# A change to a kernel

A Trainium2 kernel in raw Bass. Each change is traced through the code before it is run; then its result is given, and at the end why.

## The inputs

From the reference program:

~~~python
kernel_name = 'mk_gnn_preln_d1_gnn_r32_d316df'
_drawn_inputs = setup_inputs
def setup_inputs(seed: int=0):
    np.random.seed(seed)
    _w = jnp.asarray
    def _rec_inputs():
        import jax
        import jax.numpy as jnp
        _gk = jax.random.key(seed)
        x = -0.0009044 + 1 * jax.random.normal(jax.random.fold_in(_gk, 1), (3125, 16), jnp.float32)
        src = jax.random.randint(jax.random.fold_in(_gk, 2), (100000,), 0, 3125, jnp.int32)
        dst = jnp.minimum((3125 * jax.random.uniform(jax.random.fold_in(_gk, 3), (100000,)) ** 2.0).astype(jnp.int32), 99999)
        _o = jnp.argsort(dst, stable=True)
        src = src[_o]
        dst = dst[_o]
        edge_attr_8 = 0.000398945 + 1.00003 * jax.random.normal(jax.random.fold_in(_gk, 11), (100000, 8), jnp.float32)
        return (x, src, dst, edge_attr_8)
    x, src, dst, edge_attr_8 = _rec_inputs()
    def _L0_gnn_setup():
        import jax, jax.numpy as jnp
        import numpy as np
        N_NODES = 3125
        N_EDGES = 25000
        IN_C = 16
        OUT_C = 16
        EDGE_DIM = 8
        HIDDEN = 64
        def _layernorm(h, w, b, eps=1e-05):
            mu = jnp.mean(h, axis=-1, keepdims=True)
            var = jnp.mean(jnp.square(h - mu), axis=-1, keepdims=True)
            return (h - mu) * jax.lax.rsqrt(var + eps) * w + b
        key = jax.random.key(seed)
        ks = jax.random.split(key, 12)
        x = jax.random.normal(ks[0], (N_NODES, IN_C), dtype=jnp.float32)
        edge_index = jax.random.randint(ks[1], (2, N_EDGES), 0, N_NODES, dtype=jnp.int64)
        edge_attr = jax.random.normal(ks[2], (N_EDGES, EDGE_DIM), dtype=jnp.float32)
        s1 = 1.0 / np.sqrt(EDGE_DIM)
        s2 = 1.0 / np.sqrt(HIDDEN)
        s3 = 1.0 / np.sqrt(IN_C)
        W1 = jax.random.uniform(ks[3], (EDGE_DIM, HIDDEN), jnp.float32, -s1, s1)
        b1 = jax.random.uniform(ks[4], (HIDDEN,), jnp.float32, -s1, s1)
        W2 = jax.random.uniform(ks[5], (HIDDEN, OUT_C * IN_C), jnp.float32, -s2, s2)
        b2 = jax.random.uniform(ks[6], (OUT_C * IN_C,), jnp.float32, -s2, s2)
        root = jax.random.uniform(ks[7], (IN_C, OUT_C), jnp.float32, -s3, s3)
        bias = jnp.zeros((OUT_C,), jnp.float32)
        ln_w = jnp.ones((OUT_C,), jnp.float32)
        ln_b = jnp.zeros((OUT_C,), jnp.float32)
        return {'x': x, 'edge_index': edge_index, 'edge_attr': edge_attr, 'W1': W1, 'b1': b1, 'W2': W2, 'b2': b2, 'root': root, 'bias': bias, 'ln_w': ln_w, 'ln_b': ln_b}
    _L0_gnn_all = _L0_gnn_setup()
    _L0_gnn_in = {k: v for k, v in _L0_gnn_all.items() if k in ('W1', 'b1', 'W2', 'b2', 'root', 'bias', 'ln_w', 'ln_b')}
    del _L0_gnn_all
    return {'x': x, 'src': src, 'dst': dst, 'edge_attr_8': edge_attr_8, 'L0_gnn_W1': _L0_gnn_in['W1'], 'L0_gnn_b1': _L0_gnn_in['b1'], 'L0_gnn_W2': _L0_gnn_in['W2'], 'L0_gnn_b2': _L0_gnn_in['b2'], 'L0_gnn_root': _L0_gnn_in['root'], 'L0_gnn_bias': _L0_gnn_in['bias'], 'L0_gnn_ln_w': _L0_gnn_in['ln_w'], 'L0_gnn_ln_b': _L0_gnn_in['ln_b']}
def setup_inputs(seed=0):
    import zlib
    import numpy as np
    out = dict(_drawn_inputs(seed))
    spreads = {'L0_gnn_bias': (0.0, 0.1), 'L0_gnn_ln_w': (1.0, 0.2), 'L0_gnn_ln_b': (0.0, 0.1)}
    factors = {}
    for name, (base, spread) in spreads.items():
        noise = np.random.default_rng([zlib.crc32(name.encode()), seed]).standard_normal(out[name].shape)
        drawn = base * np.exp(spread * noise) if base else spread * noise
        out[name] = jnp.asarray(drawn.astype(out[name].dtype))
    for name, factor in factors.items():
        out[name] = (out[name] * factor).astype(out[name].dtype)
    return out
~~~

## The kernel

This version passes the check below.

~~~python
import concourse.bass as bass
from concourse import mybir
from contextlib import ExitStack
P = 128
N_NODES = 3125
N_EDGES = 100000
C = 16
ED = 8
HID = 64
HALVES = P // HID
TILES = 4
GE = TILES * P
HE = GE // HALVES
NG = -(-N_EDGES // GE)
WINS = -(-N_NODES // P)
SUMS = WINS * P
PAD_DST = SUMS
PE_TILE = TILES - 1
PAIR = 2
BUFS = 6
PAIRS = BUFS // PAIR
AHEAD = 4
SPAN = 32
MC = 2 * C + 1
BANK = 512
LOW = 256
CHUNKS = LOW // P
HIGHS = -(-N_NODES // LOW)
SCALE = 2.0 ** 13
FLOOR = -8.0
EPS = 1e-5
def gnn_layer(nc, x, edge_t, edge_src, edge_dst, pick_src, dst_rows, w1, b1, w2, b2, root, rows,
              x_table, span_table, out):
    fp32, i32, fp16, u8 = mybir.dt.float32, mybir.dt.int32, mybir.dt.float16, mybir.dt.uint8
    ALU, ACT, AX = mybir.AluOpType, mybir.ActivationFunctionType, mybir.AxisListType
    ROWS2 = NG // 2
    FULL = N_NODES // P
    REST = N_NODES - FULL * P
    KC = P // C
    CH = -(-WINS // KC)
    EROWS = 1 + HALVES * ED
    AC = C + 1
    with ExitStack() as ctx:
        def sb(name, shape, dt=fp32):
            return ctx.enter_context(nc.sbuf_tensor(name, shape, dt))
        def ps(name, shape):
            return ctx.enter_context(nc.psum_tensor(name, shape, fp32))
        def sem(name):
            return ctx.enter_context(nc.semaphore(name))
        x_in = sb("x_in", [P, WINS, C])
        xh = sb("xh", [P, WINS, C])
        xh_b = sb("xh_b", [P, WINS, C])
        sq = sb("sq", [P, WINS, C])
        cen = sb("cen", [P, WINS, C])
        root_part = sb("root_part", [P, WINS, C])
        stat = sb("stat", [P, 3, WINS])
        one = sb("one", [P, 1])
        eps = sb("eps", [P, 1])
        warm = sb("warm", [P, 1])
        row_params = sb("row_params", [P, 3, C])
        ident = sb("ident", [P, P])
        root_diag = sb("root_diag", [P, P])
        close = sb("close", [MC, AC])
        xT = sb("xT", [P, CH, P])
        node_i = sb("node_i", [P, SUMS], i32)
        dst_sb = sb("dst_sb", [ROWS2, 2, GE], i32)
        span_f = sb("span_f", [ROWS2, 2, 2], i32)
        span_w = sb("span_w", [ROWS2, 2, 2], i32)
        spans = sb("spans", [1, NG * 2], i32)
        w1_diag = sb("w1_diag", [P, P])
        w2_diag = sb("w2_diag", [P, HALVES * C * C])
        xh_scaled = sb("xh_scaled", [P, WINS, C])
        pick_hi = sb("pick_hi", [P, CHUNKS, C, HIGHS], fp16)
        pick_lo = sb("pick_lo", [P, CHUNKS, C, HIGHS], fp16)
        lower_f = sb("lower_f", [HIGHS, C, HIGHS])
        lower = sb("lower", [HIGHS, C, HIGHS], fp16)
        minus_i = sb("minus_i", [P, CHUNKS], i32)
        minus = sb("minus", [P, CHUNKS])
        tiny = sb("tiny", [P, 1])
        ea = [sb(f"ea{i}", [P, HE]) for i in range(BUFS)]
        src_ix = [sb(f"src_ix{i}", [P, TILES], i32) for i in range(BUFS)]
        dst_ix = [sb(f"dst_ix{i}", [P, TILES], i32) for i in range(BUFS)]
        mx = [sb(f"mx{i}", [P, TILES, MC]) for i in range(BUFS)]
        pick_ix = [sb(f"pick_ix{i}", [P, PAIR * P], i32) for i in range(PAIRS)]
        low_away = sb("low_away", [P, CHUNKS, PAIR * P], fp16)
        high_away = sb("high_away", [HIGHS, PAIR * P], fp16)
        low_hot = [sb(f"low_hot{i}", [P, CHUNKS, PAIR * P], fp16) for i in range(PAIRS)]
        high_hot = [sb(f"high_hot{i}", [HIGHS, PAIR * P], fp16) for i in range(PAIRS)]
        hT = [sb(f"hT{i}", [P, HE]) for i in range(2)]
        prod = [sb(f"prod{i}", [P, TILES, C, C]) for i in range(2)]
        onehot = [sb(f"onehot{i}", [P, TILES, SPAN]) for i in range(BUFS)]
        onehot_x = sb("onehot_x", [P, TILES, SPAN])
        acc = sb("acc", [MC, SUMS])
        sums = [ps(f"sums{i}", [P, BANK]) for i in range(2)]
        hps = ps("hps", [P, BANK])
        picked = ps("picked", [P, BANK])
        we = [ps(f"we{i}", [P, TILES, C * C]) for i in range(2)]
        pT = we[0][:, 0:2, :].rearrange("p t c -> p (t c)")
        closed = we[1][:, 0:2, :].rearrange("p t c -> p (t c)")[:, 0:WINS * AC]
        s_x = sem("s_x")
        s_par = sem("s_par")
        s_w = sem("s_w")
        s_dst = sem("s_dst")
        s_one = sem("s_one")
        s_fill = sem("s_fill")
        s_ones = sem("s_ones")
        s_warm = sem("s_warm")
        s_eaz = sem("s_eaz")
        s_eaf = sem("s_eaf")
        s_iota = sem("s_iota")
        s_id0 = sem("s_id0")
        s_id = sem("s_id")
        s_low = sem("s_low")
        s_byte = sem("s_byte")
        s_minus = sem("s_minus")
        s_dz = sem("s_dz")
        s_diag = sem("s_diag")
        s_close0 = sem("s_close0")
        s_close = sem("s_close")
        s_v = sem("s_v")
        s_var = sem("s_var")
        s_sd = sem("s_sd")
        s_xh = sem("s_xh")
        s_table = sem("s_table")
        s_tables = sem("s_tables")
        s_xT = sem("s_xT")
        s_xTc = sem("s_xTc")
        s_root = sem("s_root")
        s_rootc = sem("s_rootc")
        s_spanw = sem("s_spanw")
        s_spand = sem("s_spand")
        s_span = sem("s_span")
        s_ea = [sem(f"s_ea{i}") for i in range(BUFS)]
        s_src = [sem(f"s_src{i}") for i in range(BUFS)]
        s_dst_ix = [sem(f"s_dst_ix{i}") for i in range(BUFS)]
        s_gath = [sem(f"s_gath{i}") for i in range(BUFS)]
        s_pix = [sem(f"s_pix{i}") for i in range(PAIRS)]
        s_away = sem("s_away")
        s_hots = sem("s_hots")
        s_pick = sem("s_pick")
        s_sel = sem("s_sel")
        s_hps = sem("s_hps")
        s_h = sem("s_h")
        s_we = sem("s_we")
        s_prod = sem("s_prod")
        s_msg = sem("s_msg")
        s_oh = sem("s_oh")
        s_sum = sem("s_sum")
        s_ohx = sem("s_ohx")
        s_sumx = sem("s_sumx")
        s_acc = sem("s_acc")
        s_all = sem("s_all")
        s_closed = sem("s_closed")
        s_pre = sem("s_pre")
        s_act = sem("s_act")
        s_fin = sem("s_fin")
        s_out = sem("s_out")
        block = ctx.enter_context(nc.Block())
        ROUNDS = NG // BUFS
        def ahead(n, b, early, k, m):
            new = early + m if early is not None and early + m < BUFS else None
            return n + m, (b + m) % BUFS, new, k + (b + m) // BUFS
        def loop_groups(eng, step):
            for n in range(BUFS):
                step(n, n, n, 1)
            with eng.Fori(1, ROUNDS) as it:
                for b in range(BUFS):
                    step(it * BUFS + b, b, None, it + 1)
            for n in range(ROUNDS * BUFS, NG):
                step(n, n % BUFS, None, n // BUFS + 1)
        def groups_left(n):
            return NG - 1 - n if isinstance(n, int) else NG
        def first_node(eng, n):
            return eng.value_load(spans[0:1, bass.ds(2 * n, 1)], min_val=0, max_val=N_NODES - 1)
        def further_spans(eng, n):
            return eng.value_load(spans[0:1, bass.ds(2 * n + 1, 1)], min_val=0, max_val=N_NODES // SPAN)
        @block.sync
        def _(sp):
            sp.dma_start(x_in[:, :, :], x.rearrange("(w p) c -> p w c", p=P)).then_inc(s_x, 16)
            def load(n, b, early, k):
                if early is None:
                    sp.wait_ge(s_hps, n - BUFS + 1)
                sp.dma_start(ea[b][1:EROWS, :], edge_t[bass.ds(n, 1), :, :].rearrange("a f e -> (a f) e")).then_inc(s_ea[b], 16)
                if early is None:
                    sp.wait_ge(s_gath[b], 16 * PE_TILE * (k - 1))
                sp.dma_start(src_ix[b][:, :], edge_src[bass.ds(n, 1), :, :].rearrange("a p t -> (a p) t")).then_inc(s_src[b], 16)
                if early is None:
                    sp.wait_ge(s_msg, n - BUFS + 2)
                sp.dma_start(dst_ix[b][:, :], edge_dst[bass.ds(n, 1), :, :].rearrange("a p t -> (a p) t")).then_inc(s_dst_ix[b], 16)
                if b % PAIR == 0:
                    q = b // PAIR
                    if early is None:
                        sp.wait_ge(s_hots, (k - 2) * PAIRS + (q + 1))
                    sp.dma_start(pick_ix[q][:, :], pick_src[bass.ds((k - 1) * PAIRS + q, 1), :]
                                 .to_broadcast([P, PAIR * P])).then_inc(s_pix[q], 16)
            sp.wait_ge(s_eaz, BUFS)
            load(0, 0, 0, 1)
            load(1, 1, 1, 1)
            sp.wait_ge(s_xh, 1)
            sp.dma_start(x_table.rearrange("(w p) c -> p w c", p=P), xh[:, :, :]).then_inc(s_table, 16)
            load(2, 2, 2, 1)
            sp.wait_ge(s_spanw, 1)
            sp.dma_start(span_table.rearrange("(r k) -> r k", k=4), span_w[:, :, :].rearrange("r a b -> r (a b)")).then_inc(s_spand, 16)
            sp.wait_ge(s_spand, 16)
            sp.dma_start(spans[:, :], span_table.rearrange("(a k) -> a k", a=1)).then_inc(s_span, 16)
            for n in range(3, BUFS):
                load(n, n, n, 1)
            with sp.Fori(1, ROUNDS) as it:
                for b in range(BUFS):
                    load(it * BUFS + b, b, None, it + 1)
            for n in range(ROUNDS * BUFS, NG):
                load(n, n % BUFS, None, n // BUFS + 1)
            sp.wait_ge(s_table, 16)
            sp.wait_ge(s_fin, 1)
            sp.dma_start(out[0:FULL * P, :].rearrange("(w p) c -> p w c", p=P), cen[:, 0:FULL, :]).then_inc(s_out, 16)
            sp.dma_start(out[FULL * P:N_NODES, :], cen[0:REST, FULL, :]).then_inc(s_out, 16)
            sp.wait_ge(s_out, 32)
        @block.gpsimd
        def _(pool):
            for b in range(BUFS):
                nc.gpsimd.memset(ea[b][:, :], 0.0).then_inc(s_eaz, 1)
            nc.gpsimd.memset(root_diag[:, :], 0.0).then_inc(s_dz, 1)
            nc.gpsimd.memset(ident[:, :], 0.0).then_inc(s_id0, 1)
            nc.gpsimd.memset(lower_f[:, :, :], FLOOR).then_inc(s_id0, 1)
            nc.gpsimd.iota(minus_i[:, :], pattern=[[-P, CHUNKS]], base=0, channel_multiplier=-1).then_inc(s_byte, 1)
            pool.wait_ge(s_eaz, BUFS)
            for b in range(BUFS):
                nc.gpsimd.memset(ea[b][0:1, :], 1.0).then_inc(s_eaf, 1)
            pool.wait_ge(s_id0, 2)
            nc.gpsimd.affine_select(out=ident[:, :], in_=ident[:, :], compare_op=ALU.not_equal, fill=1.0,
                                    base=0, pattern=[[-1, P]], channel_multiplier=1).then_inc(s_id, 1)
            nc.gpsimd.affine_select(out=lower_f[:, :, :], in_=lower_f[:, :, :], compare_op=ALU.not_equal, fill=0.0,
                                    base=0, pattern=[[0, C], [-1, HIGHS]], channel_multiplier=1).then_inc(s_low, 1)
            nc.gpsimd.iota(node_i[:, :], pattern=[[1, SUMS]], base=0, channel_multiplier=0).then_inc(s_iota, 1)
            added = pool.alloc_register("groups_added")
            pool.reg_mov(added, 3)
            pool.wait_ge(s_table, 16)
            def gather(n, b, early, k):
                if early is None and not isinstance(n, int):
                    so_far = pool.snap(added, min_val=1, max_val=NG)
                    filled = pool.snap(16 * k)
                    pool.wait_ge(s_src[b], filled)
                    pool.wait_ge(s_pick, so_far)
                    pool.reg_add(added, added, 1)
                else:
                    pool.wait_ge(s_src[b], 16 * k)
                    if early is None:
                        pool.wait_ge(s_pick, n - BUFS + 3)
                for t in range(PE_TILE):
                    pool.indirect_dma_start(
                        out=mx[b][:, t, C + 1:MC], out_offset=None, in_=x_table,
                        in_offset=bass.IndirectOffsetOnAxis(ap=src_ix[b][:, t:t + 1], axis=0)).then_inc(s_gath[b], 16)
            loop_groups(pool, gather)
        @block.scalar
        def _(act):
            act.dma_start(dst_sb[:, :, :], dst_rows.rearrange("(r h) e -> r h e", h=2)).then_inc(s_dst, 16)
            act.wait_ge(s_one, 3)
            nc.scalar.activation(warm[:, 0:1], one[:, :], ACT.Sqrt).then_inc(s_warm, 1)
            act.wait_ge(s_var, 1)
            nc.scalar.activation(stat[:, 1, :], stat[:, 0, :], ACT.Sqrt, scale=1.0 / C, bias=eps[:, :]).then_inc(s_sd, 1)
            act.wait_ge(s_fill, 2)
            for h in range(HALVES):
                act.dma_start(w1_diag[1 + h * ED:1 + (h + 1) * ED, h * HID:(h + 1) * HID], w1).then_inc(s_w, 16)
                act.dma_start(w1_diag[0:1, h * HID:(h + 1) * HID], b1).then_inc(s_w, 16)
                act.dma_start(w2_diag[h * HID:(h + 1) * HID, h * C * C:(h + 1) * C * C], w2).then_inc(s_w, 16)
            act.wait_ge(s_dz, 1)
            for k in range(KC):
                act.dma_start(root_diag[k * C:(k + 1) * C, k * C:(k + 1) * C], root).then_inc(s_diag, 16)
            act.dma_start(row_params[:, :, :], rows).then_inc(s_par, 16)
            act.wait_ge(s_close0, 1)
            act.dma_start(close[AC:MC, 0:C], b2).then_inc(s_close, 16)
            act.wait_ge(s_minus, 1)
            def pick_hots(n, b, early, k):
                q = b // PAIR
                act.wait_ge(s_pix[q], 16 * k)
                if early is None or early >= PAIR:
                    act.wait_ge(s_hots, (k - 1) * PAIRS + q)
                byte = pick_ix[q][:, :].bitcast(u8).rearrange("p (e k) -> p k e", k=4)
                for c in range(CHUNKS):
                    nc.scalar.activation(low_away[:, c, :], byte[:, 0, :], ACT.Abs, bias=minus[:, c:c + 1])
                nc.scalar.activation(high_away[:, :], byte[0:HIGHS, 1, :], ACT.Abs, bias=minus[0:HIGHS, 0:1]).then_inc(s_away, 1)
                if early is None:
                    act.wait_ge(s_pick, n - BUFS + PAIR)
                act.wait_ge(s_away, (k - 1) * PAIRS + (q + 1))
                nc.scalar.activation(low_hot[q][:, :, :], low_away[:, :, :], ACT.Relu, bias=tiny[:, :], scale=-1.0 / SCALE)
                nc.scalar.activation(high_hot[q][:, :], high_away[:, :], ACT.Relu, bias=one[0:HIGHS, :],
                                     scale=-1.0).then_inc(s_hots, 1)
            def hidden(n, b, early, k):
                act.wait_ge(s_hps, n + 1)
                if early is None or early >= 2:
                    act.wait_ge(s_we, n - 1)
                nc.scalar.activation(hT[b % 2][:, :], hps[:, 0:HE], ACT.Silu).then_inc(s_h, 1)
            def step(n, b, early, k):
                if groups_left(n) >= 1:
                    hidden(*ahead(n, b, early, k, 1))
                if b % PAIR == 0 and groups_left(n) >= AHEAD:
                    pick_hots(*ahead(n, b, early, k, AHEAD))
            for n in range(0, AHEAD, PAIR):
                pick_hots(n, n, n, 1)
            hidden(0, 0, 0, 1)
            loop_groups(act, step)
            act.wait_ge(s_warm, 1)
            nc.scalar.activation(warm[:, 0:1], one[:, :], ACT.Sqrt).then_inc(s_warm, 1)
            act.wait_ge(s_var, 2)
            nc.scalar.activation(stat[:, 1, :], stat[:, 0, :], ACT.Sqrt, scale=1.0 / C, bias=eps[:, :]).then_inc(s_sd, 1)
            act.wait_ge(s_warm, 2)
            nc.scalar.activation(warm[:, 0:1], one[:, :], ACT.Silu).then_inc(s_warm, 1)
            act.wait_ge(s_pre, 1)
            nc.scalar.activation(sq[:, :, :], cen[:, :, :], ACT.Silu).then_inc(s_act, 1)
        @block.tensor
        def _(pe):
            pe.wait_ge(s_xh, 1)
            pe.wait_ge(s_id, 1)
            flat = xh[:, :, :].rearrange("p w c -> p (w c)")
            for k in range(CH):
                cols = min(P, WINS * C - k * P)
                nc.tensor.transpose(pT[0:cols, k * P:(k + 1) * P], flat[:, k * P:k * P + cols],
                                    ident[:, :]).then_inc(s_xT, 1)
            pe.wait_ge(s_xTc, 1)
            pe.wait_ge(s_diag, 16 * KC)
            for k in range(CH):
                cols = min(P, WINS * C - k * P)
                nc.tensor.matmul(pT[:, k * P:k * P + cols], xT[0:cols, k, :], root_diag[0:cols, 0:cols],
                                 start=True, stop=True).then_inc(s_root, 1)
            def hidden(n, b, early, k):
                pe.wait_ge(s_ea[b], 16 * k)
                if early is None or early >= 1:
                    pe.wait_ge(s_h, n)
                nc.tensor.matmul(hps[:, 0:HE], w1_diag[:, :], ea[b][:, :], start=True, stop=True).then_inc(s_hps, 1)
            def edge_matrices(n, b, early, k):
                pe.wait_ge(s_h, n + 1)
                if early is None or early >= 2:
                    pe.wait_ge(s_prod, n - 1)
                for j in range(TILES // HALVES):
                    last = nc.tensor.matmul(we[b % 2][:, HALVES * j:HALVES * (j + 1), :], hT[b % 2][:, j * P:(j + 1) * P],
                                            w2_diag[:, :], start=True, stop=True)
                last.then_inc(s_we, 1)
            def pick(n, b, early, k):
                q, at = b // PAIR, (b % PAIR) * P
                if b % PAIR == 0:
                    pe.wait_ge(s_hots, (k - 1) * PAIRS + (q + 1))
                if early is None or early >= 1:
                    pe.wait_ge(s_sel, n)
                to = picked[:, 0:C * HIGHS]
                for c in range(CHUNKS):
                    for part in (pick_hi, pick_lo):
                        nc.tensor.matmul(to, low_hot[q][:, c, at:at + P], part[:, c, :, :],
                                         start=(c == 0 and part is pick_hi), stop=False)
                nc.tensor.matmul(to, high_hot[q][:, at:at + P], lower[:, :, :], start=False, stop=True).then_inc(s_pick, 1)
            def sum_span(hot, b):
                for t in range(TILES):
                    last = nc.tensor.matmul(sums[b % 2][0:MC, 0:SPAN], mx[b][:, t, :], hot[:, t, :],
                                            start=(t == 0), stop=(t == TILES - 1))
                return last
            def scatter(n, b):
                more = further_spans(pe, n)
                pe.wait_ge(s_oh, n + 1)
                pe.wait_ge(s_msg, n + 1)
                sum_span(onehot[b], b).then_inc(s_sum, 1)
                with pe.If(more):
                    with pe.Fori(0, more):
                        pe.reg_add(done, done, 1)
                        pe.wait_ge(s_ohx, pe.snap(done, min_val=1, max_val=NG * N_NODES))
                        sum_span(onehot_x, b).then_inc(s_sumx, 1)
            pe.wait_ge(s_w, 16 * 3 * HALVES)
            pe.wait_ge(s_eaf, BUFS)
            done = pe.alloc_register("further_done")
            pe.reg_mov(done, 0)
            hidden(0, 0, 0, 1)
            pe.wait_ge(s_tables, 3)
            pick(0, 0, 0, 1)
            pe.wait_ge(s_rootc, 1)
            edge_matrices(0, 0, 0, 1)
            hidden(1, 1, 1, 1)
            pick(1, 1, 1, 1)
            pe.wait_ge(s_ones, BUFS)
            pe.wait_ge(s_span, 16)
            def step(n, b, early, k):
                left = groups_left(n)
                if left >= 1:
                    edge_matrices(*ahead(n, b, early, k, 1))
                if left >= 2:
                    hidden(*ahead(n, b, early, k, 2))
                scatter(n, b)
                if left >= 2:
                    pick(*ahead(n, b, early, k, 2))
            loop_groups(pe, step)
            pe.wait_ge(s_all, 1)
            pe.wait_ge(s_close, 16)
            for w in range(WINS):
                last = nc.tensor.matmul(closed[:, w * AC:(w + 1) * AC], acc[:, w * P:(w + 1) * P], close[:, :],
                                        start=True, stop=True)
            last.then_inc(s_closed, 1)
        @block.vector
        def _(dve):
            chain = [0]
            def link(ins):
                chain[0] += 1
                ins.then_inc(s_v, 1)
                dve.wait_ge(s_v, chain[0])
            def wide(ap, k=C):
                return ap.rearrange("p (w a) -> p w a", a=1).to_broadcast([P, WINS, k])
            def param(k):
                return row_params[:, k:k + 1, :].to_broadcast([P, WINS, C])
            def norm(dst, src, nth):
                link(nc.vector.tensor_reduce(stat[:, 0, :], src, axis=AX.X, op=ALU.add))
                link(nc.vector.scalar_tensor_tensor(dst, wide(stat[:, 0, :]), -1.0 / C, src, ALU.mult, ALU.add))
                link(nc.vector.tensor_tensor(sq[:, :, :], dst, dst, ALU.mult))
                nc.vector.tensor_reduce(stat[:, 0, :], sq[:, :, :], axis=AX.X, op=ALU.add).then_inc(s_var, 1)
                dve.wait_ge(s_sd, nth)
                link(nc.vector.reciprocal(stat[:, 2, :], stat[:, 1, :]))
            nc.vector.memset(one[:, :], 1.0).then_inc(s_one, 1)
            nc.vector.memset(eps[:, :], EPS).then_inc(s_one, 1)
            nc.vector.memset(tiny[:, :], 1.0 / SCALE).then_inc(s_one, 1)
            nc.vector.memset(w1_diag[:, :], 0.0).then_inc(s_fill, 1)
            nc.vector.memset(w2_diag[:, :], 0.0).then_inc(s_fill, 1)
            for b in range(BUFS):
                nc.vector.memset(mx[b][:, :, C:C + 1], 1.0).then_inc(s_ones, 1)
            dve.wait_ge(s_x, 16)
            norm(cen[:, :, :], x_in[:, :, :], 1)
            nc.vector.scalar_tensor_tensor(xh[:, :, :], cen[:, :, :], 0.0, wide(stat[:, 2, :]),
                                           ALU.max, ALU.mult).then_inc(s_xh, 1)
            dve.wait_ge(s_dst, 16)
            nc.vector.tensor_reduce(span_f[:, :, 0], dst_sb[:, :, :], axis=AX.X, op=ALU.min)
            link(nc.vector.tensor_reduce(span_f[:, :, 1], dst_sb[:, :, :], axis=AX.X, op=ALU.max))
            nc.vector.tensor_copy(span_w[:, :, 0], span_f[:, :, 0])
            link(nc.vector.scalar_tensor_tensor(span_f[:, :, 1], span_f[:, :, 1], float(N_NODES - 1), span_f[:, :, 0],
                                                ALU.min, ALU.subtract))
            nc.vector.tensor_scalar(span_w[:, :, 1], span_f[:, :, 1], SPAN.bit_length() - 1, None,
                                    ALU.arith_shift_right).then_inc(s_spanw, 1)
            dve.wait_ge(s_byte, 1)
            nc.vector.tensor_copy(minus[:, :], minus_i[:, :]).then_inc(s_minus, 1)
            dve.wait_ge(s_xh, 1)
            link(nc.vector.tensor_scalar(xh_scaled[:, :, :], xh[:, :, :], SCALE, None, ALU.mult))
            nc.vector.memset(pick_hi[:, :, :, :], 0.0)
            link(nc.vector.memset(pick_lo[:, :, :, :], 0.0))
            for c in range(CHUNKS):
                n_high = len(range(c, WINS, CHUNKS))
                of = xh_scaled[:, c:WINS:CHUNKS, :].rearrange("p w c -> p c w")
                link(nc.vector.tensor_copy(pick_hi[:, c, :, 0:n_high], of))
                nc.vector.tensor_tensor(pick_lo[:, c, :, 0:n_high], of, pick_hi[:, c, :, 0:n_high],
                                        ALU.subtract).then_inc(s_tables, 1)
            dve.wait_ge(s_low, 1)
            nc.vector.tensor_copy(lower[:, :, :], lower_f[:, :, :]).then_inc(s_tables, 1)
            dve.wait_ge(s_id, 1)
            nc.vector.tensor_copy(close[:, :], ident[0:MC, 0:AC]).then_inc(s_close0, 1)
            full = (WINS * C) // P
            rest = WINS * C - full * P
            dve.wait_ge(s_xT, CH)
            nc.vector.tensor_copy(xT[:, 0:full, :], pT[:, 0:full * P].rearrange("p (k n) -> p k n", n=P))
            nc.vector.tensor_copy(xT[0:rest, full, :], pT[0:rest, full * P:(full + 1) * P]).then_inc(s_xTc, 1)
            nc.vector.memset(acc[:, :], 0.0).then_inc(s_acc, 1)
            dve.wait_ge(s_root, CH)
            dve.wait_ge(s_par, 16)
            nc.vector.tensor_tensor(root_part[:, :, :], pT[:, 0:WINS * C].rearrange("p (w c) -> p w c", c=C), param(0),
                                    ALU.add).then_inc(s_rootc, 1)
            link(nc.vector.tensor_tensor(xh_b[:, :, :], xh[:, :, :], param(2), ALU.add))
            def select(n, b, early, k):
                dve.wait_ge(s_pick, n + 1)
                nc.vector.tensor_reduce(mx[b][:, PE_TILE, C + 1:MC],
                                        picked[:, 0:C * HIGHS].rearrange("p (c h) -> p c h", h=HIGHS),
                                        axis=AX.X, op=ALU.max).then_inc(s_sel, 1)
            def span_hots(hot, b, node):
                nodes = node_i[:, bass.ds(node, SPAN)].rearrange("p (a j) -> p a j", a=1).to_broadcast([P, TILES, SPAN])
                dst = dst_ix[b][:, :].rearrange("p (t a) -> p t a", a=1).to_broadcast([P, TILES, SPAN])
                return nc.vector.tensor_tensor(hot[:, :, :], nodes, dst, ALU.is_equal)
            def one_hots(n, b, early, k):
                node = first_node(dve, n)
                dve.wait_ge(s_dst_ix[b], 16 * k)
                if early is None:
                    dve.wait_ge(s_sum, n - BUFS + 1)
                span_hots(onehot[b], b, node).then_inc(s_oh, 1)
            def fold(b, node, summed, count):
                writes = dve.snap(written, min_val=1, max_val=NG * N_NODES)
                dve.wait_ge(summed, count)
                dve.wait_ge(s_acc, writes)
                nc.vector.tensor_tensor(acc[:, bass.ds(node, SPAN)], sums[b % 2][0:MC, 0:SPAN], acc[:, bass.ds(node, SPAN)],
                                        ALU.add).then_inc(s_acc, 1)
                dve.reg_add(written, written, 1)
            def collect(n, b):
                node = first_node(dve, n)
                more = further_spans(dve, n)
                fold(b, node, s_sum, n + 1)
                with dve.If(more):
                    dve.reg_mov(start, node)
                    with dve.Fori(0, more):
                        dve.reg_add(start, start, SPAN)
                        at = dve.snap(start, min_val=0, max_val=N_NODES - 1)
                        span_hots(onehot_x, b, at).then_inc(s_ohx, 1)
                        dve.reg_add(further, further, 1)
                        fold(b, at, s_sumx, dve.snap(further, min_val=1, max_val=NG * N_NODES))
            written = dve.alloc_register("acc_written")
            dve.reg_mov(written, 1)
            start = dve.alloc_register("span_start")
            further = dve.alloc_register("further_begun")
            dve.reg_mov(further, 0)
            dve.wait_ge(s_iota, 1)
            dve.wait_ge(s_span, 16)
            one_hots(0, 0, 0, 1)
            select(0, 0, 0, 1)
            def step(n, b, early, k):
                left = groups_left(n)
                dve.wait_ge(s_gath[b], 16 * PE_TILE * k)
                dve.wait_ge(s_sel, n + 1)
                dve.wait_ge(s_we, n + 1)
                xs = mx[b][:, :, C + 1:MC].rearrange("p t (a c) -> p t a c", a=1).to_broadcast([P, TILES, C, C])
                nc.vector.tensor_tensor(prod[b % 2][:, :, :, :], we[b % 2][:, :, :].rearrange("p t (o i) -> p t o i", i=C),
                                        xs, ALU.mult).then_inc(s_prod, 1)
                if left >= 1:
                    one_hots(*ahead(n, b, early, k, 1))
                if not (isinstance(n, int) and n == 0):
                    collect(n - 1, (b - 1) % BUFS)
                dve.wait_ge(s_prod, n + 1)
                nc.vector.tensor_reduce(mx[b][:, :, 0:C], prod[b % 2][:, :, :, :], axis=AX.X, op=ALU.add).then_inc(s_msg, 1)
                if left >= 1:
                    select(*ahead(n, b, early, k, 1))
            loop_groups(dve, step)
            collect(NG - 1, (NG - 1) % BUFS)
            dve.drain().then_inc(s_all, 1)
            dve.wait_ge(s_closed, 1)
            by_node = closed.rearrange("p (w c) -> p w c", c=AC)
            link(nc.vector.tensor_scalar(stat[:, 0, :], by_node[:, :, C], 1.0, None, ALU.max))
            link(nc.vector.reciprocal(stat[:, 2, :], stat[:, 0, :]))
            link(nc.vector.tensor_tensor(cen[:, :, :], by_node[:, :, 0:C], wide(stat[:, 2, :]), ALU.mult))
            link(nc.vector.tensor_tensor(root_part[:, :, :], cen[:, :, :], root_part[:, :, :], ALU.add))
            norm(cen[:, :, :], root_part[:, :, :], 2)
            link(nc.vector.tensor_tensor(cen[:, :, :], cen[:, :, :], wide(stat[:, 2, :]), ALU.mult))
            link(nc.vector.tensor_tensor(cen[:, :, :], cen[:, :, :], param(1), ALU.mult))
            nc.vector.tensor_tensor(cen[:, :, :], cen[:, :, :], xh_b[:, :, :], ALU.add).then_inc(s_pre, 1)
            dve.wait_ge(s_act, 1)
            nc.vector.tensor_tensor(cen[:, :, :], sq[:, :, :], x_in[:, :, :], ALU.add).then_inc(s_fin, 1)
def kernel(x, src, dst, edge_attr_8, L0_gnn_W1, L0_gnn_b1, L0_gnn_W2, L0_gnn_b2, L0_gnn_root, L0_gnn_bias,
           L0_gnn_ln_w, L0_gnn_ln_b):
    import numpy as np
    import concourse.bacc as bacc
    from concourse.bass_utils import run_bass_kernel_spmd as run
    pad = NG * GE - N_EDGES
    src_p = np.pad(np.asarray(src), (0, pad)).reshape(NG, TILES, P)
    dst_p = np.pad(np.asarray(dst), (0, pad), constant_values=PAD_DST).reshape(NG, TILES, P)
    ea_p = np.pad(np.asarray(edge_attr_8), ((0, pad), (0, 0))).reshape(NG, TILES // HALVES, HALVES, P, ED)
    arrays = {
        "x": np.pad(np.asarray(x), ((0, WINS * P - N_NODES), (0, 0))),
        "edge_t": ea_p.transpose(0, 2, 4, 1, 3).reshape(NG, HALVES * ED, HE),
        "edge_src": src_p.transpose(0, 2, 1),
        "edge_dst": dst_p.transpose(0, 2, 1),
        "pick_src": src_p[:, PE_TILE].reshape(NG // PAIR, PAIR * P),
        "dst_rows": dst_p.reshape(NG, GE),
        "w1": np.asarray(L0_gnn_W1),
        "b1": np.asarray(L0_gnn_b1)[None, :],
        "w2": np.asarray(L0_gnn_W2).reshape(HID, C, C).transpose(0, 2, 1).reshape(HID, C * C),
        "b2": np.asarray(L0_gnn_b2).reshape(C, C),
        "root": np.asarray(L0_gnn_root),
        "rows": np.broadcast_to(np.stack([np.asarray(L0_gnn_bias), np.asarray(L0_gnn_ln_w), np.asarray(L0_gnn_ln_b)]),
                                (P, 3, C)),
    }
    arrays = {k: np.ascontiguousarray(v) for k, v in arrays.items()}
    nc = bacc.Bacc("TRN2", target_bir_lowering=False, num_devices=1)
    aps = {k: nc.dram_tensor(k, v.shape, mybir.dt.from_np(v.dtype), kind="ExternalInput").ap() for k, v in arrays.items()}
    x_table = nc.dram_tensor("x_table", (WINS * P, C), mybir.dt.float32, kind="Internal").ap()
    span_table = nc.dram_tensor("span_table", (NG * 2,), mybir.dt.int32, kind="Internal").ap()
    out = nc.dram_tensor("out", (N_NODES, C), mybir.dt.float32, kind="ExternalOutput").ap()
    gnn_layer(nc, x_table=x_table, span_table=span_table, out=out, **aps)
    return run(nc, [arrays], core_ids=[0]).results[0]["out"]
~~~

## The check

Each version is built for the chip and then run in the instruction-level simulator with its race detector on. The run must end, and the outputs must be finite and agree with the reference within bounds. A version can fail by a data race, a semaphore race, a deadlock, NaN or inf, wrong values, a read of memory that it has not written, or a refusal by the build. The simulator fills memory that was never written with NaN and refuses most reads of bytes that still belong to an earlier tile.

## Change 1, to the kernel above

~~~diff
--- before.py
+++ after.py
@@ -33,7 +33,7 @@
               x_table, span_table, out):
     fp32, i32, fp16, u8 = mybir.dt.float32, mybir.dt.int32, mybir.dt.float16, mybir.dt.uint8
     ALU, ACT, AX = mybir.AluOpType, mybir.ActivationFunctionType, mybir.AxisListType
-    ROWS2 = NG // 2
+    PAIRS_ALL = NG // PAIR
     FULL = N_NODES // P
     REST = N_NODES - FULL * P
     KC = P // C
@@ -63,9 +63,9 @@
         close = sb("close", [MC, AC])
         xT = sb("xT", [P, CH, P])
         node_i = sb("node_i", [P, SUMS], i32)
-        dst_sb = sb("dst_sb", [ROWS2, 2, GE], i32)
-        span_f = sb("span_f", [ROWS2, 2, 2], i32)
-        span_w = sb("span_w", [ROWS2, 2, 2], i32)
+        dst_sb = sb("dst_sb", [PAIRS_ALL, 2, GE], i32)
+        span_f = sb("span_f", [PAIRS_ALL, 2, 2], i32)
+        span_w = sb("span_w", [PAIRS_ALL, 2, PAIR], i32)
         spans = sb("spans", [1, NG * 2], i32)
         w1_diag = sb("w1_diag", [P, P])
         w2_diag = sb("w2_diag", [P, HALVES * C * C])
@@ -149,6 +149,8 @@
         s_ohx = sem("s_ohx")
         s_sumx = sem("s_sumx")
         s_acc = sem("s_acc")
+        s_accx = sem("s_accx")
+        s_settled = sem("s_settled")
         s_all = sem("s_all")
         s_closed = sem("s_closed")
         s_pre = sem("s_pre")
@@ -157,6 +159,7 @@
         s_out = sem("s_out")
         block = ctx.enter_context(nc.Block())
         ROUNDS = NG // BUFS
+        FURTHER = 1
         def ahead(n, b, early, k, m):
             new = early + m if early is not None and early + m < BUFS else None
             return n + m, (b + m) % BUFS, new, k + (b + m) // BUFS
@@ -170,10 +173,10 @@
                 step(n, n % BUFS, None, n // BUFS + 1)
         def groups_left(n):
             return NG - 1 - n if isinstance(n, int) else NG
-        def first_node(eng, n):
-            return eng.value_load(spans[0:1, bass.ds(2 * n, 1)], min_val=0, max_val=N_NODES - 1)
-        def further_spans(eng, n):
-            return eng.value_load(spans[0:1, bass.ds(2 * n + 1, 1)], min_val=0, max_val=N_NODES // SPAN)
+        def as_node(eng, register):
+            return eng.snap(register, min_val=0, max_val=N_NODES - 1)
+        def as_count(eng, register):
+            return eng.snap(register, min_val=0, max_val=N_NODES // SPAN)
         @block.sync
         def _(sp):
             sp.dma_start(x_in[:, :, :], x.rearrange("(w p) c -> p w c", p=P)).then_inc(s_x, 16)
@@ -185,7 +188,7 @@
                     sp.wait_ge(s_gath[b], 16 * PE_TILE * (k - 1))
                 sp.dma_start(src_ix[b][:, :], edge_src[bass.ds(n, 1), :, :].rearrange("a p t -> (a p) t")).then_inc(s_src[b], 16)
                 if early is None:
-                    sp.wait_ge(s_msg, n - BUFS + 2)
+                    sp.wait_ge(s_prod, n - BUFS + 4 - b % PAIR)
                 sp.dma_start(dst_ix[b][:, :], edge_dst[bass.ds(n, 1), :, :].rearrange("a p t -> (a p) t")).then_inc(s_dst_ix[b], 16)
                 if b % PAIR == 0:
                     q = b // PAIR
@@ -233,19 +236,19 @@
                                     base=0, pattern=[[0, C], [-1, HIGHS]], channel_multiplier=1).then_inc(s_low, 1)
             nc.gpsimd.iota(node_i[:, :], pattern=[[1, SUMS]], base=0, channel_multiplier=0).then_inc(s_iota, 1)
             added = pool.alloc_register("groups_added")
-            pool.reg_mov(added, 3)
+            pool.reg_mov(added, 4)
             pool.wait_ge(s_table, 16)
             def gather(n, b, early, k):
                 if early is None and not isinstance(n, int):
-                    so_far = pool.snap(added, min_val=1, max_val=NG)
+                    so_far = pool.snap(pool.snap(added, min_val=1, max_val=NG) - b % PAIR)
                     filled = pool.snap(16 * k)
                     pool.wait_ge(s_src[b], filled)
-                    pool.wait_ge(s_pick, so_far)
+                    pool.wait_ge(s_we, so_far)
                     pool.reg_add(added, added, 1)
                 else:
                     pool.wait_ge(s_src[b], 16 * k)
                     if early is None:
-                        pool.wait_ge(s_pick, n - BUFS + 3)
+                        pool.wait_ge(s_we, n - BUFS + 4 - b % PAIR)
                 for t in range(PE_TILE):
                     pool.indirect_dma_start(
                         out=mx[b][:, t, C + 1:MC], out_offset=None, in_=x_table,
@@ -347,21 +350,26 @@
                         nc.tensor.matmul(to, low_hot[q][:, c, at:at + P], part[:, c, :, :],
                                          start=(c == 0 and part is pick_hi), stop=False)
                 nc.tensor.matmul(to, high_hot[q][:, at:at + P], lower[:, :, :], start=False, stop=True).then_inc(s_pick, 1)
-            def sum_span(hot, b):
+            def sum_span(hot, b, bank=None):
+                bank = b % 2 if bank is None else bank
                 for t in range(TILES):
-                    last = nc.tensor.matmul(sums[b % 2][0:MC, 0:SPAN], mx[b][:, t, :], hot[:, t, :],
+                    last = nc.tensor.matmul(sums[bank][0:MC, 0:SPAN], mx[b][:, t, :], hot[:, t, :],
                                             start=(t == 0), stop=(t == TILES - 1))
                 return last
             def scatter(n, b):
-                more = further_spans(pe, n)
-                pe.wait_ge(s_oh, n + 1)
                 pe.wait_ge(s_msg, n + 1)
                 sum_span(onehot[b], b).then_inc(s_sum, 1)
-                with pe.If(more):
-                    with pe.Fori(0, more):
-                        pe.reg_add(done, done, 1)
-                        pe.wait_ge(s_ohx, pe.snap(done, min_val=1, max_val=NG * N_NODES))
-                        sum_span(onehot_x, b).then_inc(s_sumx, 1)
+            more = [pe.alloc_register(f"more{i}") for i in range(PAIR)]
+            def load_pair(n, b, k):
+                pe.reg_load(more, spans[0:1, bass.ds(((k - 1) * PAIRS + b // PAIR) * 2 * PAIR + PAIR, PAIR)])
+            def scatter_further(n, b):
+                with pe.If(as_count(pe, more[0]) + as_count(pe, more[1])):
+                    for i in range(PAIR):
+                        with pe.If(as_count(pe, more[i])):
+                            with pe.Fori(0, as_count(pe, more[i])):
+                                pe.reg_add(done, done, 1)
+                                pe.wait_ge(s_ohx, pe.snap(done, min_val=1, max_val=NG * N_NODES))
+                                sum_span(onehot_x, (b - 1 + i) % BUFS, FURTHER).then_inc(s_sumx, 1)
             pe.wait_ge(s_w, 16 * 3 * HALVES)
             pe.wait_ge(s_eaf, BUFS)
             done = pe.alloc_register("further_done")
@@ -381,9 +389,13 @@
                     edge_matrices(*ahead(n, b, early, k, 1))
                 if left >= 2:
                     hidden(*ahead(n, b, early, k, 2))
+                if b % PAIR == 0:
+                    load_pair(n, b, k)
                 scatter(n, b)
                 if left >= 2:
                     pick(*ahead(n, b, early, k, 2))
+                if b % PAIR == PAIR - 1:
+                    scatter_further(n, b)
             loop_groups(pe, step)
             pe.wait_ge(s_all, 1)
             pe.wait_ge(s_close, 16)
@@ -423,10 +435,10 @@
             dve.wait_ge(s_dst, 16)
             nc.vector.tensor_reduce(span_f[:, :, 0], dst_sb[:, :, :], axis=AX.X, op=ALU.min)
             link(nc.vector.tensor_reduce(span_f[:, :, 1], dst_sb[:, :, :], axis=AX.X, op=ALU.max))
-            nc.vector.tensor_copy(span_w[:, :, 0], span_f[:, :, 0])
+            nc.vector.tensor_copy(span_w[:, 0, :], span_f[:, :, 0])
             link(nc.vector.scalar_tensor_tensor(span_f[:, :, 1], span_f[:, :, 1], float(N_NODES - 1), span_f[:, :, 0],
                                                 ALU.min, ALU.subtract))
-            nc.vector.tensor_scalar(span_w[:, :, 1], span_f[:, :, 1], SPAN.bit_length() - 1, None,
+            nc.vector.tensor_scalar(span_w[:, 1, :], span_f[:, :, 1], SPAN.bit_length() - 1, None,
                                     ALU.arith_shift_right).then_inc(s_spanw, 1)
             dve.wait_ge(s_byte, 1)
             nc.vector.tensor_copy(minus[:, :], minus_i[:, :]).then_inc(s_minus, 1)
@@ -464,38 +476,46 @@
                 nodes = node_i[:, bass.ds(node, SPAN)].rearrange("p (a j) -> p a j", a=1).to_broadcast([P, TILES, SPAN])
                 dst = dst_ix[b][:, :].rearrange("p (t a) -> p t a", a=1).to_broadcast([P, TILES, SPAN])
                 return nc.vector.tensor_tensor(hot[:, :, :], nodes, dst, ALU.is_equal)
+            node = [dve.alloc_register(f"node{i}") for i in range(BUFS)]
+            more = [dve.alloc_register(f"more{i}") for i in range(BUFS)]
+            start = dve.alloc_register("span_start")
+            further = dve.alloc_register("further_done")
+            dve.reg_mov(further, 0)
+            def load_pair(n, b, early, k):
+                dve.reg_load(node[b:b + PAIR] + more[b:b + PAIR],
+                             spans[0:1, bass.ds(((k - 1) * PAIRS + b // PAIR) * 2 * PAIR, 2 * PAIR)])
             def one_hots(n, b, early, k):
-                node = first_node(dve, n)
                 dve.wait_ge(s_dst_ix[b], 16 * k)
                 if early is None:
                     dve.wait_ge(s_sum, n - BUFS + 1)
-                span_hots(onehot[b], b, node).then_inc(s_oh, 1)
-            def fold(b, node, summed, count):
-                writes = dve.snap(written, min_val=1, max_val=NG * N_NODES)
-                dve.wait_ge(summed, count)
-                dve.wait_ge(s_acc, writes)
-                nc.vector.tensor_tensor(acc[:, bass.ds(node, SPAN)], sums[b % 2][0:MC, 0:SPAN], acc[:, bass.ds(node, SPAN)],
-                                        ALU.add).then_inc(s_acc, 1)
-                dve.reg_add(written, written, 1)
-            def collect(n, b):
-                node = first_node(dve, n)
-                more = further_spans(dve, n)
-                fold(b, node, s_sum, n + 1)
-                with dve.If(more):
-                    dve.reg_mov(start, node)
-                    with dve.Fori(0, more):
-                        dve.reg_add(start, start, SPAN)
-                        at = dve.snap(start, min_val=0, max_val=N_NODES - 1)
-                        span_hots(onehot_x, b, at).then_inc(s_ohx, 1)
-                        dve.reg_add(further, further, 1)
-                        fold(b, at, s_sumx, dve.snap(further, min_val=1, max_val=NG * N_NODES))
-            written = dve.alloc_register("acc_written")
-            dve.reg_mov(written, 1)
-            start = dve.alloc_register("span_start")
-            further = dve.alloc_register("further_begun")
-            dve.reg_mov(further, 0)
+                span_hots(onehot[b], b, as_node(dve, node[b])).then_inc(s_oh, 1)
+            def fold(bank, at):
+                return nc.vector.tensor_tensor(acc[:, bass.ds(at, SPAN)], sums[bank][0:MC, 0:SPAN],
+                                               acc[:, bass.ds(at, SPAN)], ALU.add)
+            def fold_first(n, b):
+                dve.wait_ge(s_acc, n + 1)
+                dve.wait_ge(s_sum, n + 1)
+                fold(b % 2, as_node(dve, node[b])).then_inc(s_acc, 1)
+            def fold_further(n, b):
+                before = (b - 1) % BUFS
+                with dve.If(as_count(dve, more[before]) + as_count(dve, more[b])):
+                    for i in (before, b):
+                        with dve.If(as_count(dve, more[i])):
+                            dve.reg_mov(start, node[i])
+                            with dve.Fori(0, as_count(dve, more[i])):
+                                dve.reg_add(start, start, SPAN)
+                                span_hots(onehot_x, i, as_node(dve, start)).then_inc(s_ohx, 1)
+                                dve.reg_add(further, further, 1)
+                                count = dve.snap(further, min_val=1, max_val=NG * N_NODES)
+                                folded = dve.snap(n + 2)
+                                dve.wait_ge(s_sumx, count)
+                                dve.wait_ge(s_acc, folded)
+                                fold(FURTHER, as_node(dve, start)).then_inc(s_accx, 1)
+                                dve.wait_ge(s_accx, count)
+                                dve.sem_inc(s_settled, 1)
             dve.wait_ge(s_iota, 1)
             dve.wait_ge(s_span, 16)
+            load_pair(0, 0, 0, 1)
             one_hots(0, 0, 0, 1)
             select(0, 0, 0, 1)
             def step(n, b, early, k):
@@ -507,15 +527,20 @@
                 nc.vector.tensor_tensor(prod[b % 2][:, :, :, :], we[b % 2][:, :, :].rearrange("p t (o i) -> p t o i", i=C),
                                         xs, ALU.mult).then_inc(s_prod, 1)
                 if left >= 1:
+                    select(*ahead(n, b, early, k, 1))
                     one_hots(*ahead(n, b, early, k, 1))
                 if not (isinstance(n, int) and n == 0):
-                    collect(n - 1, (b - 1) % BUFS)
+                    fold_first(n - 1, (b - 1) % BUFS)
                 dve.wait_ge(s_prod, n + 1)
                 nc.vector.tensor_reduce(mx[b][:, :, 0:C], prod[b % 2][:, :, :, :], axis=AX.X, op=ALU.add).then_inc(s_msg, 1)
-                if left >= 1:
-                    select(*ahead(n, b, early, k, 1))
+                if b % PAIR == 0:
+                    if left >= PAIR:
+                        load_pair(*ahead(n, b, early, k, PAIR))
+                    if not (isinstance(n, int) and n == 0):
+                        fold_further(n - 1, (b - 1) % BUFS)
             loop_groups(dve, step)
-            collect(NG - 1, (NG - 1) % BUFS)
+            fold_first(NG - 1, (NG - 1) % BUFS)
+            fold_further(NG - 1, (NG - 1) % BUFS)
             dve.drain().then_inc(s_all, 1)
             dve.wait_ge(s_closed, 1)
             by_node = closed.rearrange("p (w c) -> p w c", c=AC)
~~~

### Trace

1. The diff in order.
- `ROWS2` becomes `PAIRS_ALL` (98). `span_w` becomes [98, 2, 2], with kind before group.
- `s_accx`, `s_settled` and `FURTHER = 1` are new. `value_load` helpers give way to `snap` helpers.
- The `dst_ix` refill waits on `s_prod`, not `s_msg`. The gather waits on `s_we`, not `s_pick`, and its register starts at 4.
- `sum_span` gains a bank. `scatter` loses its `s_oh` wait. Further spans run once per pair, in `sums[1]`.
- The span copies write the new layout.
- The Vector side gets `node`/`more` registers, `load_pair`, `fold_first` and `fold_further`. `select` moves ahead of `one_hots`.

2. Constants. NG = ceil(100000/512) = 196, ROUNDS = 32, and the static tail is 192..195. BUFS is even, so the parity of n equals the parity of b. Pairs are 0..97.

3. Table layout. `span_w[:, 0, :]` takes two starts and `span_w[:, 1, :]` two counts, so each pair's four words are start, start, count, count. The Vector load begins at pair*4 and fills `node[b:b+2] + more[b:b+2]`. The tensor load begins at pair*4+2 and takes two. Pair 97 ends at word 391 of 392. From the loop's last trip (it = 31, b = 4, k = 32), `ahead` by 2 gives b = 0, k = 33, pair 96, which is group 192. The words match. Both engines wait for `s_span` before their first load.

4. Are registers overwritten while live? At even n, `load_pair` fills the slots of n+2 and n+3, formerly n-4 and n-3. Those were last used by `fold_further(n-3)` in step n-2. `fold_further(n-1)`, issued after the load, uses other slots. `one_hots(n+2)` comes in step n+1. At n = 192 pair 194/195 is loaded; at 194, `left` is 1 and nothing is. On the tensor side, `more` is loaded at an even step and used at the next odd one. Closed.

5. Can `dst_ix[b]` be refilled before a further span reads it? For n = 6 the wait is `s_prod` >= 4, which is prod(3). Group 0's further reads sit in `fold_further(1)` in step 2, before prod(3). For n = 7 the wait is 6-2 = 4, again prod(3); group 1 has the same last reader. For n = 100 the value is 98, prod(97); old group 94 is finished in `fold_further(95)`, step 96. The PSUM page states that Vector's queue is strict FIFO and that engine-attached updates fire on completion.

6. Can the gather overwrite `mx[b]` too early? At n = 6 `added` is 4, so `s_we` >= 4, edge_matrices(3). That is issued in tensor step 2, after `scatter_further(1)` in step 1. At n = 7 it is 5-1 = 4, the same point. At n = 192 the static formula gives 190, edge_matrices(189), issued in step 188 after `scatter_further(187)`; old group 186 is in that pair. Matmuls complete in program order, as the Trainium skill's TensorE page states. The Vector read of old `mx` is prod(n-6); edge_matrices(n-3) itself waited for `s_prod` >= n-4, which covers it.

7. Does early `select(n)` overwrite a live `mx` tile or read an unfinished `picked`? It waits for `s_pick` n+1. pick(n) is in tensor step n-2, after every scatter of group n-6. The next pick waits for `s_sel`, and prod(n) waits for `s_sel` n+1. Ordered both ways.

8. The removed `s_oh` wait: `scatter(n)` waits for msg(n). `one_hots(n)` is issued in Vector step n-1, then prod(n) follows, then a wait on prod(n), then msg(n). FIFO completion carries the one-hot write. Reuse of `onehot[b]` still waits for `s_sum` n-5, which is scatter(n-6).

9. Bank `sums[1]` is shared by odd groups and all further spans. For pair (0, 1): scatter(1) writes it; Vector step 2 runs fold_first(1), then `span_hots` raises `s_ohx`; only then may the tensor engine write bank 1. Its next odd use, scatter(3), waits for msg(3), in step 3 after all of `fold_further(1)`. Meanwhile scatter(2) uses bank 0, last folded by fold_first(0) in step 1. Inside the loop, Vector waits for `s_sumx`, folds, waits for `s_accx`, and only then starts the next hot tile. No overlap of bank or of `onehot_x`.

10. The accumulator. The memset gives `s_acc` = 1; fold_first(n) waits n+1. For pair (0, 1), further folds wait for 3 = memset plus two folds. Further folds count on `s_accx`, and each is awaited before the next start or a later fold_first. `s_settled` is incremented but nothing waits on it, so no wait is disturbed. `further` and `done` count across pairs without reset, and both engines visit the same slots in order. Starts stay at most 3124, ending at column 3155 of 3200.

11. Does pairing create a cycle? For odd n, scatter_further(n) needs Vector step n+1 to pass. That needs edge_matrices(n+1) and pick(n+2), both earlier in tensor step n. It needs `dst_ix` for n+2, whose refill wants `s_prod` n-1, already past. gather(n+1) wants `s_we` n-1, also past. Had `select` stayed after `fold_further`, nothing would break here either, since the pick precedes.

12. Does the later `s_prod` wait starve ScalarE? Even load n holds its `pick_ix` copy until prod(n-3). ScalarE waits for that copy in its step n-4, but after hidden(n-3), so edge_matrices(n-3) has its `hT`. prod(n-3) also needs pick(n-3), whose hots date from ScalarE step n-8, and fold_further(n-5), served at the end of tensor step n-5. With n = 6: prod(3) needs hidden(3), done in ScalarE step 2 before pick_hots(6). No cycle. The end: tensor step 195 runs scatter_further(195), answered by the closing fold_further on slots 2 and 3.

13. Builder points. `dve.snap(n + 2)` gets a plain integer at n = 1, at n = 3 and in the tail; `more0`, `more1` and `further_done` name registers on two engines; `reg_load` takes a list. The printed lines show no rule against these, though none of them shows it accepted. The operands of the altered Vector and tensor instructions keep their memories and dtypes, and each fold has only one PSUM input.

14. The riskiest new access is the further-span write into `sums[1]`. It is closed by `s_ohx`, raised after fold_first, and by scatter(n+2) waiting for msg(n+2). The refill and gather counts fit exactly. The forecast is a pass, with the remaining doubt on the builder's treatment of `snap` and the register calls.

Verdict before the run: it passes the check (chance of passing: 81 in 100).

### Result

The version passed the check.

## Why change 1 passed

A near version deadlocked:

~~~text
DeadlockException: Deadlock detected!
simulate(): machine quiescent with 22 timeline(s) still parked — deadlock:
  Core 0: DVE waits for PE, PE waits for DVE.
  The program has branches, so an instruction said to be still to come may never run.
  Core 0: DVE is stuck at I-2285 (TensorReduce, kernel.py:471): s_pick (Sem162) is 185 and must be >= 186. PE I-1057 (Matmult, kernel.py:351) adds 1 on each pass of its loop, and PE is stuck in that loop at I-1207; 7 more instructions would add to it.
[cut]
~~~

From that version to this one:

~~~diff
--- before.py
+++ after.py
@@ -160,4 +160,5 @@
         block = ctx.enter_context(nc.Block())
         ROUNDS = NG // BUFS
+        FURTHER = 1
         def ahead(n, b, early, k, m):
             new = early + m if early is not None and early + m < BUFS else None
@@ -243,10 +244,10 @@
                     filled = pool.snap(16 * k)
                     pool.wait_ge(s_src[b], filled)
-                    pool.wait_ge(s_pick, so_far)
+                    pool.wait_ge(s_we, so_far)
                     pool.reg_add(added, added, 1)
                 else:
                     pool.wait_ge(s_src[b], 16 * k)
                     if early is None:
-                        pool.wait_ge(s_pick, n - BUFS + 4 - b % PAIR)
+                        pool.wait_ge(s_we, n - BUFS + 4 - b % PAIR)
                 for t in range(PE_TILE):
                     pool.indirect_dma_start(
@@ -369,5 +370,5 @@
                                 pe.reg_add(done, done, 1)
                                 pe.wait_ge(s_ohx, pe.snap(done, min_val=1, max_val=NG * N_NODES))
-                                sum_span(onehot_x, (b - 1 + i) % BUFS, 0).then_inc(s_sumx, 1)
+                                sum_span(onehot_x, (b - 1 + i) % BUFS, FURTHER).then_inc(s_sumx, 1)
             pe.wait_ge(s_w, 16 * 3 * HALVES)
             pe.wait_ge(s_eaf, BUFS)
@@ -392,8 +393,8 @@
                     load_pair(n, b, k)
                 scatter(n, b)
+                if left >= 2:
+                    pick(*ahead(n, b, early, k, 2))
                 if b % PAIR == PAIR - 1:
                     scatter_further(n, b)
-                if left >= 2:
-                    pick(*ahead(n, b, early, k, 2))
             loop_groups(pe, step)
             pe.wait_ge(s_all, 1)
@@ -510,5 +511,5 @@
                                 dve.wait_ge(s_sumx, count)
                                 dve.wait_ge(s_acc, folded)
-                                fold(0, as_node(dve, start)).then_inc(s_accx, 1)
+                                fold(FURTHER, as_node(dve, start)).then_inc(s_accx, 1)
                                 dve.wait_ge(s_accx, count)
                                 dve.sem_inc(s_settled, 1)
~~~

The easiest place to break is the new loop between PE and DVE. `select(n+2)` is issued in DVE step n+1, ahead of `fold_further(n)`, and waits for `s_pick` >= n+3. `scatter_further(n)` waits for `s_ohx`, which only `fold_further(n)` raises. PE must therefore issue `pick(n+2)` first, and this version has `pick(*ahead(n, b, early, k, 2))` before `scatter_further(n, b)`.

The near version had them reversed. Its message fits group 183: DVE needs `s_pick` 186, which is `select(185)` in step 184, while the count is 185. `pick(185)` stood behind `scatter_further(183)`, where PE was parked at I-1207, likely the `s_ohx` wait. Pairs with no further spans skip that block, so an earlier trip can get through.

Moving the pick needs a second line. With the pick first, `s_pick` >= 4 for gather 6 would be met by `pick(3)` in PE step 1, before `scatter_further(1)` had read `mx[0]`. `pool.wait_ge(s_we, ...)` waits instead for `edge_matrices(3)`, issued in step 2 after it. The old wait with the new order was not run. Both rules come from the code: each engine's program order and the counts; the message confirms the first.

On a chip. No chip run of this version is shown, and a pass in the simulator leaves that open.

The trace in hindsight. The forecast was right. Step 11 decided it: it places `pick(n+2)` earlier in tensor step n than `scatter_further(n)`, exactly the order the near version lacked. Step 6 covers the matching gather wait.

Step 6 is incomplete in one place: "edge_matrices(n-3) itself waited for `s_prod` >= n-4" is true, but the gather waits for that matmul only for even n. For odd n the gather waits for `s_we` >= n-3, which is edge_matrices(n-4), and that waited for `s_prod` >= n-5, still covering prod(n-6).

Step 13 left the builder's handling of `snap`, the register lists and the repeated names open; the pass settles that they are accepted.

To carry over. When further work that handshakes between two engines is moved to another place in their steps, list each wait that either engine meets before its side of the handshake and check that its producer is issued before the other side; then recheck any buffer-reuse wait that relied on the old order.
